# A change to a kernel

A Trainium2 kernel in raw Bass. Each change is traced through the code before it is run; then its result is given, and at the end why.

## The inputs

From the reference program:

~~~python
kernel_name = 'mk_pixart_resid_d4_seqx_r8_13fe7b'
~~~

The reference program's inputs, by name, type and shape:

~~~text
x: float32 [2, 512, 128]
ctx_1024: float32 [2, 77, 128]
condB_tau: float32 [2]
fside_BxS2_0: float32 [2, 77]
condB_pt: float32 [2]
_lenS2: int32 [2]
L0_xcond_Wq: float32 [128, 128]
L0_xcond_bq: float32 [128]
L0_xcond_Wk: float32 [128, 128]
L0_xcond_bk: float32 [128]
L0_xcond_Wv: float32 [128, 128]
L0_xcond_bv: float32 [128]
L0_xcond_Wo: float32 [128, 128]
L0_xcond_bo: float32 [128]
L0_ffn_Wr: float32 [128, 8]
L0_ffn_W1: float32 [8, 128, 512]
L0_ffn_b1: float32 [8, 512]
L0_ffn_W2: float32 [8, 512, 128]
L0_ffn_b2: float32 [8, 128]
L1_xcond_Wq: float32 [128, 128]
L1_xcond_bq: float32 [128]
L1_xcond_Wk: float32 [128, 128]
L1_xcond_bk: float32 [128]
L1_xcond_Wv: float32 [128, 128]
L1_xcond_bv: float32 [128]
L1_xcond_Wo: float32 [128, 128]
L1_xcond_bo: float32 [128]
L1_ffn_router_w: float32 [16, 128]
L1_ffn_gate_up_proj: float32 [16, 128, 256]
L1_ffn_down_proj: float32 [16, 128, 128]
L1_ffn_shared_gate_w: float32 [512, 128]
L1_ffn_shared_up_w: float32 [512, 128]
L1_ffn_shared_down_w: float32 [128, 512]
L2_xcond_W_a: float32 [128, 128]
L2_xcond_W_c: float32 [128, 256]
L2_ffn_sg: float32 [352, 128]
L2_ffn_su: float32 [352, 128]
L2_ffn_sd: float32 [128, 352]
L2_ffn_rg: float32 [7, 352, 128]
L2_ffn_ru: float32 [7, 352, 128]
L2_ffn_rd: float32 [7, 128, 352]
L2_ffn_wr: float32 [7, 128]
L2_ffn_rb: float32 [7]
L3_xcond_Wq: float32 [128, 128]
L3_xcond_bq: float32 [128]
L3_xcond_Wk: float32 [128, 128]
L3_xcond_bk: float32 [128]
L3_xcond_Wv: float32 [128, 128]
L3_xcond_bv: float32 [128]
L3_xcond_Wo: float32 [128, 128]
L3_xcond_bo: float32 [128]
L3_ffn_wqkv: float32 [2, 128, 1536]
L3_ffn_q_scale: float32 [2, 64]
L3_ffn_k_scale: float32 [2, 64]
L3_ffn_wo: float32 [2, 512, 128]
L3_ffn_ln_g: float32 [2, 128]
L3_ffn_ln_b: float32 [2, 128]
L3_ffn_w1: float32 [2, 128, 682]
L3_ffn_b1: float32 [2, 682]
L3_ffn_w2: float32 [2, 341, 128]
L3_ffn_b2: float32 [2, 128]
~~~

## The kernel

This version passes the check below. Parts that the changes do not touch are left out, as marked.

~~~python
from contextlib import ExitStack
import numpy as np
import concourse.bass as bass
from concourse import mybir
F32 = mybir.dt.float32
F32R = mybir.dt.float32r
BF16 = mybir.dt.bfloat16
U32 = mybir.dt.uint32
I32 = mybir.dt.int32
ACT = mybir.ActivationFunctionType
ALU = mybir.AluOpType
AX = mybir.AxisListType
P = 128
B = 2
S = 512
T = B * S
NT = T // P
HT = NT // B
L = 77
EPS = 1e-5
H = 16
DK = P // H
G = 4
HG = H // G
GW = HG * L
NC = -(-H * L // P)
VW = H * (DK + 1)
VG = B * NC // 4
RING = 3
WMAX = 1088
UB = 4
LH = 8
LD = 64
INNER = LH * LD
WIN = 64
QK_SCALE = 8.0
DEPTH = 2
CH3 = 3
L3W = 3 * INNER + 4 * P + 2 * CH3 * P + CH3 * P
C_ID = 0
C_KM = C_ID + P
C_DM = C_KM + HG
C_VM = C_DM + 2
C_IO = C_VM + B * NC * H
C_SH = C_IO + L + 1
C_SE = C_SH + P
C_MS = C_SE + P
NCONST = C_MS + P + WIN
V_BQ = 0
V_BK = V_BQ + 3 * G
V_BV = V_BK + 3 * G
V_B1 = V_BV + 3
V_B2 = V_B1 + 32
V_LG = V_B2 + 8
V_LB = V_LG + DEPTH
# ... lines 56 to 58 left out
V_TAU = V_B23 + DEPTH
V_DEL = V_TAU + B * L
V_PT = V_DEL + B * L
V_RB = V_PT + B
V_QS = V_RB + 8
NVEC = V_QS + DEPTH * 4 * LD
NROW = 3 * P
MOE = ("gelu", "top1", "top2")
def moe_plan():
    plans = []
    first = 0
    for kind, experts, chunks in (("gelu", 8, 4), ("top1", 4 + 16, 1), ("top2", 8, 3)):
        units = [(e, b, c) for e in range(experts) for b in range(B) for c in range(chunks)]
        plans.append(dict(kind=kind, experts=experts, chunks=chunks, first=first, units=units))
        first += experts
    return plans, first
class Count:
    def __init__(self, engine, semaphore):
        self.engine, self.semaphore, self.value = engine, semaphore, 0
    def done(self, instruction):
        self.value += 1
        instruction.then_inc(self.semaphore, 1)
    def wait(self):
        self.engine.wait_ge(self.semaphore, self.value)
def build(nc, d, out, stages):
    plans, n_ring = moe_plan()
    ctx = ExitStack()
    with ctx:
        def sb(name, shape, dt=F32, where=None):
            return (where or ctx).enter_context(nc.sbuf_tensor(name, shape, dt))
        def sem(name):
            return ctx.enter_context(nc.semaphore(name))
        ps = ctx.enter_context(nc.psum_tensor("ps", [P, 8, S], F32))
# ... lines 92 to 102 left out
        rstd = sb("rstd", [P, NT])
        mhalf = sb("mhalf", [P, 16])
        gate = sb("gate", [P, 3, S])
        prod = sb("prod", [P, 3, S])
# ... lines 107 to 189 left out
        kT = sb("kT", [P, 4, T], F32, late)
        qT = sb("qT", [P, 2, LH, P], F32, late)
        v_all = sb("v_all", [P, NT, INNER], F32, late)
        sq = sb("sq", [P, 2, INNER], F32, late)
        r1 = sb("r1", [P, 2, INNER], F32, late)
        r2 = sb("r2", [P, 2, INNER], F32, late)
        qk = sb("qk", [P, 2, 2, INNER], F32, late)
        ssq = sb("ssq", [P, 2, 2 * LH], F32, late)
        rn = sb("rn", [P, 2, 2 * LH], F32, late)
        rq = sb("rq", [P, 2, 2, LH], F32, late)
        mx3 = sb("mx3", [P, 2, LH], F32, late)
        nb3 = sb("nb3", [P, 2, LH], F32, late)
        sum3 = sb("sum3", [P, 2, LH], F32, late)
        rs3 = sb("rs3", [P, 2, LH], F32, late)
        p3 = sb("p3", [P, 2, 2, 2 * P], F32, late)
        pT3 = sb("pT3", [P, 2, 4, P], F32, late)
# ... lines 206 to 209 left out
        s = {n: sem(n) for n in (
# ... lines 211 to 222 left out
            "out_ps", "y_taken", "acc_added", "yT_ps",
            "w3hi_ready", "w3lo_ready", "rope_ready", "q3_ps", "k3_ps", "v3_ps", "sq_ready", "v3_ready", "rot_ready", "kr_ready",
            "ssq_ready", "qk_ready", "qkT_ps", "qkT_ready", "sim_ps", "nb_ready", "p3_ready",
            "pT3_ps", "pT3_even", "pT3_odd", "pv3_ps", "on3_ready", "o3_ps", "ohi_ready", "olo_ready", "o3_out", "x3_added",
            "shift_ps", "hF_ready", "kept", "kept_added",
        )}
        s_w = [s["ld_w0"], s["ld_w1"], s["ld_w2"]]
        ATT_HEAD = (0, 2, 6)
        MOE_HEAD = (1, 3, 5)
# ... lines 232 to 235 left out
        WIDTH = (1024, 384, 1088)
        before = {st: 2 * n for n, st in enumerate(order)}
# ... lines 238 to 246 left out
        LAG = {"gelu": 2, "top1": 3, "top2": 2, "geglu": 2}
        def half(t, b):
            return t[:, b * S:(b + 1) * S]
        def tiles(b):
            return range(HT * b, HT * (b + 1))
        def first_of_group(kind, e, c):
            return c == 0 and (kind != "top1" or e in (0, 4))
        def last_of_group(kind, chunks, e, c):
            return c == chunks - 1 and (kind != "top1" or e in (3, 19))
        def group_of(kind, e, b):
            if kind == "top1":
                return (0 if e < 4 else 2) + b
            return 2 * e + b
        def rows_of(kind, c):
            return 96 if kind == "top2" and c == 2 else P
        def hid_cols(kind, c, up):
            if kind == "gelu":
                return c * P
            if kind == "top1":
                return up * P
            return up * 352 + c * P
        def out_cols(kind, c):
            return {"gelu": 512, "top1": 256, "top2": 704}[kind] + c * P
# ... lines 270 to 306 left out
        def _(pe):
            def three(dst, a_h, a_l, b_h, b_l, start=True, stop=True):
                pe.matmul(dst, a_h, b_h, start=start, stop=False)
                pe.matmul(dst, a_l, b_h, start=False, stop=False)
                return pe.matmul(dst, a_h, b_l, start=False, stop=stop)
            def head(ln, jx):
                for b in range(B):
                    pe.wait_ge(s["xn_ready"], 2 * ln + b + 1)
                    for k, t in enumerate(tiles(b)):
                        last = pe.transpose(bank[6 + b][:, k * P:(k + 1) * P], xn[:, t, :], ident)
                    last.then_inc(s["xT_ps"], 1)
# ... lines 318 to 355 left out
                def scores(t):
                    pe.wait_ge(s["q_lo"], 8 * i + (8 if t >= HT or t == 0 else 4))
                    if t == 0:
                        pe.wait_ge(s["k_ready"], i + 1)
                        pe.wait_ge(s["pool_set"], 3 + i)
                    else:
                        pe.wait_ge(s["sub_done"], NT * i + t)
                    for g in range(G):
                        last = pe.matmul(bank[g][:, 0:GW], qs[:, g, t * P:(t + 1) * P], k_st[:, t // HT, g, :],
                                         start=True, stop=True)
                    last.then_inc(s["score_ps"], 1)
                def turn(t):
                    pe.wait_ge(s["exp_done"], NT * i + t + 1)
                    for k in range(3):
                        n = 3 * (NT * i + t) + k
                        if 3 * t + k >= 2:
                            pe.wait_ge(s["pt_ready"], n - 1)
                        for c in range(4 * k, min(4 * k + 4, NC)):
                            last = pe.transpose(bank[4 + n % 2][:, (c % 4) * P:(c % 4 + 1) * P],
                                                e_sb[:, t % 2, c * P:(c + 1) * P], ident)
                        last.then_inc(s["pt_ps"], 1)
                def values(t):
                    pe.wait_ge(s["pt_ready"], 3 * (NT * i + t) + 3)
                    if t == 0:
                        pe.wait_ge(s["v_ready"], VG * (i + 1))
                    if t > 0:
                        pe.wait_ge(s["on_ready"], NT * i + t)
                    for c in range(NC):
                        last = pe.matmul(bank[7][:, 0:VW], pT[:, t % 2, c * P:(c + 1) * P],
                                         v_bd[:, (t // HT) * NC + c, :, :].rearrange("p h d -> p (h d)"),
                                         start=(c == 0), stop=(c == NC - 1))
                    last.then_inc(s["pv_ps"], 1)
                def turn_out(b):
                    pe.wait_ge(s["on_ready"], NT * i + HT * b + HT)
                    if b == 1:
                        pe.wait_ge(s["x_added"], before[("att", i)] + 1)
                    for k, t in enumerate(tiles(b)):
                        last = pe.transpose(bank[6][:, k * P:(k + 1) * P], on[:, t, :], ident)
                    last.then_inc(s["oT_ps"], 1)
                def project(b):
                    pe.wait_ge(s["oT_lo_ready"], 2 * i + b + 1)
                    pe.wait_ge(s["brow_ready"], i + 1)
                    for k in range(HT):
                        c = slice(k * P, (k + 1) * P)
                        pe.matmul(bank[6][:, c], ones[:, :], brow[:, :], start=True, stop=False)
                        last = three(bank[6][:, c], oT_hi[:, c], oT_lo[:, c], wo_hi[:, :], wo_lo[:, :], start=False)
                    last.then_inc(s["ao_ps"], 1)
# ... lines 403 to 470 left out
                def hid_w(e, c, up):
                    slot, c0 = (p["first"] + e) % RING, hid_cols(kind, c, up)
                    w = slice(c0, c0 + rows_of(kind, c))
                    return w_hi[:, slot, w], w_lo[:, slot, w]
                def out_w(e, c, r):
                    slot, c0 = (p["first"] + e) % RING, out_cols(kind, c)
                    return w_hi[0:r, slot, c0:c0 + P], w_lo[0:r, slot, c0:c0 + P]
# ... lines 478 to 518 left out
            def local(layer):
# ... lines 520 to 543 left out
                def turn_qk(t, what):
                    if what == 0:
                        pe.wait_ge(s["qk_ready"], n0 + t + 1)
                    if 2 * t + what > 0:
                        pe.wait_ge(s["qkT_ready"], 2 * (n0 + t) + what)
                    for c in range(4):
                        last = pe.transpose(bank[5][:, c * P:(c + 1) * P], qk[:, t % 2, what, c * P:(c + 1) * P], ident)
                    last.then_inc(s["qkT_ps"], 1)
                def sim(q):
                    t, pair = divmod(q, 4)
                    w = P + (WIN if t % HT else 0)
                    g = 4 * n0 + q
                    if pair == 0:
                        pe.wait_ge(s["qkT_ready"], 2 * (n0 + t) + 2)
                    if q >= 2:
                        pe.wait_ge(s["p3_ready"], g - 1)
                    for hh in range(2):
                        dst = bank[q % 2][:, hh * 192:hh * 192 + w]
                        pe.matmul(dst, ident_b[:, :], mask[:, P + WIN - w:P + WIN], start=True, stop=False)
                        last = pe.matmul(dst, qT[:, t % 2, 2 * pair + hh, :], kT[:, pair, (t + 1) * P - w:(t + 1) * P],
                                         start=False, stop=True)
                    last.then_inc(s["sim_ps"], 1)
                def turn_p(q):
                    t, pair = divmod(q, 4)
                    g = 4 * n0 + q
                    pe.wait_ge(s["p3_ready"], g + 1)
                    if q >= 2:
                        pe.wait_ge(s["pT3_odd" if q % 2 else "pT3_even"], g // 2)
                    for hh in range(2):
                        for blk in range(0 if t % HT else 1, 2):
                            k = 2 * hh + blk
                            last = pe.transpose(bank[2 + q % 2][:, k * P:(k + 1) * P],
                                                p3[:, q % 2, hh, blk * P:(blk + 1) * P], ident)
                    last.then_inc(s["pT3_ps"], 1)
                def pv(q):
                    t, pair = divmod(q, 4)
                    g = 4 * n0 + q
                    pe.wait_ge(s["pT3_odd" if q % 2 else "pT3_even"], g // 2 + 1)
                    pe.wait_ge(s["v3_ready"], n0 + t + 1)
                    if pair == 0 and t > 0:
                        pe.wait_ge(s["on3_ready"], n0 + t)
                    for hh in range(2):
                        h = 2 * pair + hh
                        blks = range(0 if t % HT else 1, 2)
                        for blk in blks:
# ... lines 589 to 600 left out
                for q in range(4 * NT):
                    t, pair = divmod(q, 4)
                    if pair < 2 and t + 1 < NT:
                        turn_qk(t + 1, pair)
                    if pair < 3 and t + 2 < NT:
                        proj(t + 2, pair)
                    turn_p(q)
                    if q + 2 < 4 * NT:
# ... lines 609 to 614 left out
                def out3(t):
                    pe.wait_ge(s["olo_ready"], n0 + t + 1)
                    if t >= 4:
                        pe.wait_ge(s["x3_added"], n0 + t - 3)
                    for c in range(4):
                        w = slice(3 * INNER + c * P, 3 * INNER + (c + 1) * P)
                        cc = slice(c * P, (c + 1) * P)
                        last = three(bank[4 + t % 4][:, 0:P], o_hi[:, t % 2, cc], o_lo[:, t % 2, cc],
                                     w3_hi[:, w], w3_lo[:, w], start=(c == 0), stop=(c == 3))
                    last.then_inc(s["o3_out"], 1)
# ... lines 625 to 640 left out
                def hid_w(e, c, up):
                    w0 = 4 * INNER + ((1 - up) * CH3 + c) * P
                    return w3_hi[:, w0:w0 + P], w3_lo[:, w0:w0 + P]
                def out_w(e, c, r):
                    w0 = 4 * INNER + (2 * CH3 + c) * P
                    return w3_hi[:, w0:w0 + P], w3_lo[:, w0:w0 + P]
# ... lines 647 to 655 left out
        def _(act):
            step = Count(act, s["act_step"])
            def split_w(n):
                m = 0 if n < 8 else 1 if n < 28 else 2
                act.wait_ge(s_w[n % RING], 16 * (n // RING + 1))
                if n >= RING:
                    act.wait_ge(s["out_ps"], units_through[n - RING])
                act.activation(w_hi[:, n % RING, 0:WIDTH[m]], w_raw[:, n % RING, 0:WIDTH[m]], ACT.Copy)\
                    .then_inc(s["whi_ready"], 1)
            def head(jx):
                for b in range(B):
                    act.wait_ge(s["xT_ps"], 2 * jx + b + 1)
                    act.activation(half(x_hi, b), bank[6 + b], ACT.Copy).then_inc(s["xhi_ready"], 1)
# ... lines 669 to 677 left out
                def out_hi(b):
                    act.wait_ge(s["oT_ps"], 2 * i + b + 1)
                    if b == 1:
                        act.wait_ge(s["ao_ps"], 2 * i + 1)
                    act.activation(oT_hi[:, :], bank[6], ACT.Copy).then_inc(s["oT_hi_ready"], 1)
# ... lines 683 to 740 left out
            def routed(m):
                head(MOE_HEAD[m])
                act.wait_ge(s["rt_sub"], m + 1)
                if m == 1:
                    act.activation(sm[:, 0, :], m8[:, :, 0], ACT.Exp, scale=-1.0).then_inc(s["rt_exp"], 1)
                else:
                    ne = 8 if m == 0 else 7
                    act.activation(lg[:, :, 0:ne], lg[:, :, 0:ne], ACT.Exp).then_inc(s["rt_exp"], 1)
                feed_forward(plans[m]["kind"], m, plans[m]["units"])
# ... lines 750 to 763 left out
            def split_w3(layer, part):
                w = (slice(0, 3 * INNER), slice(3 * INNER, L3W))[part]
                act.wait_ge(s["ld_w3"], 32 * (layer + 1))
                if layer == 1 and part == 1:
                    act.wait_ge(s["out_ps"], unit_base[4])
                act.activation(w3_hi[:, w], w3_raw[:, w], ACT.Copy).then_inc(s["w3hi_ready"], 1)
            def local(layer):
# ... lines 771 to 782 left out
                def square(t, what):
                    act.wait_ge(s[("q3_ps", "k3_ps")[what]], n0 + t + 1)
                    if t > 0 and what == 0:
                        act.wait_ge(s["ssq_ready"], n0 + t)
                    act.activation(sq[:, what, :], bank[6 + what], ACT.Square).then_inc(s["sq_ready"], 1)
                def take_v(t):
                    act.wait_ge(s["v3_ps"], n0 + t + 1)
                    act.activation(v_all[:, t, :], bank[6], ACT.Copy).then_inc(s["v3_ready"], 1)
                def take_qk(t, what):
                    act.wait_ge(s["qkT_ps"], 2 * (n0 + t) + what + 1)
                    src = bank[5].rearrange("p (c n) -> p c n", c=4)
                    if what:
                        act.activation(kT[:, :, t * P:(t + 1) * P], src, ACT.Copy).then_inc(s["qkT_ready"], 1)
                        return
                    if t == 0:
                        act.wait_ge(s["pool_set"], 6)
                    act.activation(qT[0:LD, t % 2, 0:LH:2, :], src[0:LD], ACT.Copy)
                    act.activation(qT[LD:P, t % 2, 1:LH:2, :], src[LD:P], ACT.Copy).then_inc(s["qkT_ready"], 1)
                def exps(q):
                    t, pair = divmod(q, 4)
                    w = P + (WIN if t % HT else 0)
                    g = 4 * n0 + q
# ... lines 805 to 807 left out
                    for hh in range(2):
                        h = 2 * pair + hh
                        last = act.activation(p3[:, q % 2, hh, 2 * P - w:2 * P], bank[q % 2][:, hh * 192:hh * 192 + w],
                                              ACT.Exp, bias=nb3[:, t % 2, h:h + 1], scale=rq[:, t % 2, 0, h:h + 1],
                                              accum_out=sum3[:, t % 2, h:h + 1])
                    last.then_inc(s["p3_ready"], 1)
                def take_p(q):
                    t = q // 4
                    act.wait_ge(s["pT3_ps"], 4 * n0 + q + 1)
                    if q >= 2:
                        act.wait_ge(s["pv3_ps"], 4 * n0 + q - 1)
                    blk = slice(0 if t % HT else 1, 2)
                    src = bank[3].rearrange("p (h k n) -> p h k n", h=2, k=2)[:, :, blk, :]
                    act.activation(pT3[:, 1, :, :].rearrange("p (h k) n -> p h k n", h=2)[:, :, blk, :], src, ACT.Copy)\
                        .then_inc(s["pT3_odd"], 1)
# ... lines 823 to 826 left out
                take_qk(0, 0)
                take_qk(0, 1)
                for q in range(4 * NT):
                    t, pair = divmod(q, 4)
                    exps(q)
                    if q and q % 2 == 0:
                        take_p(q - 1)
                    if pair < 2 and t + 1 < NT:
                        take_qk(t + 1, pair)
                    if pair < 2 and t + 2 < NT:
                        square(t + 2, pair)
                    if pair == 2 and t + 2 < NT:
                        take_v(t + 2)
                take_p(4 * NT - 1)
                if layer == 0 and ("loc", 1) in order:
                    split_w3(1, 0)
                for t in range(NT):
                    act.wait_ge(s["o3_ps"], n0 + t + 1)
                    if t >= 2:
                        act.wait_ge(s["o3_out"], n0 + t - 1)
                    act.activation(o_hi[:, t % 2, :], bank[t % 4], ACT.Copy).then_inc(s["ohi_ready"], 1)
                for b in range(B):
                    act.wait_ge(s["xT_ps"], 2 * jf + b + 1)
                    act.activation(ytmp[:, b, :], bank[6 + b], ACT.Identity, bias=vec[:, V_LB + layer:V_LB + layer + 1],
                                   scale=vec[:, V_LG + layer:V_LG + layer + 1]).then_inc(s["hF_ready"], 1)
                    act.wait_ge(s["hF_ready"], 2 * layer + b + 1)
                    act.activation(half(x_hi, b), ytmp[:, b, :], ACT.Copy).then_inc(s["xhi_ready"], 1)
                feed_forward("geglu", m, [(0, b, c) for b in range(B) for c in range(CH3)])
            if n_ring:
                split_w(0)
            for what, i in order:
                {"att": attention, "moe": routed, "l2x": lambda i: l2_attention(), "loc": local}[what](i)
                if (what, i) == ("att", 0):
                    act.wait_ge(s["gauss_d2"], 1)
                    act.activation(gauss[:, :, :], gauss[:, :, :], ACT.Exp, scale=-1.0 / 128.0)\
                        .then_inc(s["gauss_ready"], 1)
        @block.gpsimd
        def _(pool):
            step = Count(pool, s["pool_step"])
            def split_w(n):
                m = 0 if n < 8 else 1 if n < 28 else 2
                pool.wait_ge(s["whi_ready"], n + 1)
                w = slice(0, WIDTH[m])
                pool.tensor_tensor(w_lo[:, n % RING, w], w_raw[:, n % RING, w], w_hi[:, n % RING, w].bitcast(F32),
                                   ALU.subtract).then_inc(s["wlo_ready"], 1)
            def norm(ln):
                for b in range(B):
                    pool.wait_ge(s["ve_ready"], 2 * ln + b + 1)
                    pool.tensor_tensor(rstd[:, HT * b:HT * b + HT], ve[:, HT * b:HT * b + HT], mhalf[:, 0:HT], ALU.pow)\
                        .then_inc(s["rstd_ready"], 1)
            def attention(i):
                if i > 0:
                    pool.wait_ge(s["x_added"], before[("att", i)])
                step.done(pool.memset(e_sb[:, :, H * L:NC * P], 0.0))
                step.wait()
                pool.memset(qs[96:P, :, :].bitcast(F32), 1.0).then_inc(s["pool_set"], 1)
                pool.wait_ge(s["pool_set"], 3 + i)
                norm(ATT_HEAD[i])
            def routed(m):
                p = plans[m]
                kind, gb, cb = p["kind"], group_base[m], cb_base[m]
                norm(MOE_HEAD[m])
                skip = {"gelu": 0, "top1": 4, "top2": 1}[kind]
                def weights_of(e):
                    w = e - skip
                    if w == 0:
                        pool.wait_ge(s["ld_row"], 64 * (m + 1))
                    if w >= 2:
                        if kind == "top1":
                            pool.wait_ge(s["scaled"], 2 * (w - 1))
                        else:
                            pool.wait_ge(s["y_taken"], gb + 2 * (e - 1))
                    pool.wait_ge(s["wlo_ready"], min(p["first"] + max(e - 1, 0) + 2, n_ring))
                    if kind != "top1" and e >= 3:
                        pool.wait_ge(s["acc_added"], 14 * (m // 2) + 2 * (e - 2))
                    pool.partition_broadcast(cB[:, w % 2, :], crow[32 * (w % 4):32 * (w % 4) + 1, w // 4, :], P)\
                        .then_inc(s["cb_ready"], 1)
                    pool.wait_ge(s["cb_ready"], cb + w + 1)
                def add(e, b):
                    pool.wait_ge(s["y_taken"], gb + 2 * e + b + 1)
                    pool.tensor_tensor(half(acc, b), half(acc, b), ytmp[:, b, :], ALU.add).then_inc(s["acc_added"], 1)
                for e in range(p["experts"]):
                    if p["first"] + e + 1 < n_ring:
                        split_w(p["first"] + e + 1)
                    if e == 0 and skip == 0:
                        weights_of(0)
                    if kind != "top1" and e - 1 >= 1:
                        add(e - 1, 0)
                        add(e - 1, 1)
                    if e + 1 >= skip and e + 1 < p["experts"]:
                        weights_of(e + 1)
                if kind != "top1":
                    add(p["experts"] - 1, 0)
                    add(p["experts"] - 1, 1)
            def split_w3(layer, part):
                w = (slice(0, 3 * INNER), slice(3 * INNER, L3W))[part]
                pool.wait_ge(s["w3hi_ready"], 2 * layer + part + 1)
                pool.tensor_tensor(w3_lo[:, w], w3_raw[:, w], w3_hi[:, w].bitcast(F32), ALU.subtract)\
                    .then_inc(s["w3lo_ready"], 1)
            def local(layer):
                n0 = NT * layer
                if layer == 0:
                    pool.wait_ge(s["x_added"], before[("loc", 0)])
                    norm(7)
                    step.done(pool.memset(p3[:, :, :, 0:WIN], 0.0))
                    step.wait()
                    pool.memset(qT[:, :, :, :], 0.0).then_inc(s["pool_set"], 1)
                    split_w3(0, 0)
                for t in range(NT):
                    n = n0 + t
                    pool.wait_ge(s["kr_ready"], n + 1)
                    if t >= 2:
                        pool.wait_ge(s["qkT_ps"], 2 * n - 2)
                    pool.tensor_tensor(qk[:, t % 2, :, :], r1[:, :, :], r2[:, :, :], ALU.add)
                    pool.wait_ge(s["ssq_ready"], n + 1)
                    step.done(pool.tensor_tensor(rn[:, t % 2, :], ssq[:, t % 2, :], mhalf[:, 0:2 * LH], ALU.pow))
                    step.wait()
                    k = qk[:, t % 2, 1, :].rearrange("p (h d) -> p h d", h=LH)
                    pool.tensor_tensor(k, k, rn[:, t % 2, LH:2 * LH].unsqueeze(2).to_broadcast([P, LH, LD]), ALU.mult)\
                        .then_inc(s["qk_ready"], 1)
                    if t == 1:
                        split_w3(layer, 1)
                if layer == 0 and ("loc", 1) in order:
                    split_w3(1, 0)
                norm(8 + layer)
                if layer == 1:
                    pool.wait_ge(s["xn_ready"], 2 * 9 + 2)
                    pool.wait_ge(s["kept"], 1)
                    pool.tensor_tensor(x[:, :, :], x[:, :, :], kept[:, :, :], ALU.add).then_inc(s["kept_added"], 1)
            pool.memset(mhalf[:, :], -0.5).then_inc(s["pool_set"], 1)
            pool.memset(ones[:, :], 1.0).then_inc(s["pool_set"], 1)
            if n_ring:
                split_w(0)
            for what, i in order:
                {"att": attention, "moe": routed, "l2x": lambda i: norm(L2_HEAD), "loc": local}[what](i)
        @block.vector
        def _(dve):
            step = Count(dve, s["dve_step"])
            def then(instruction):
                step.done(instruction)
                step.wait()
            def split_low(dst, full, upper):
                return dve.tensor_tensor(dst, full, upper.bitcast(F32), ALU.subtract)
            def statistics(b):
                for t in tiles(b):
                    last = dve.bn_stats(stats[:, t, 0:6], x[:, t, :])
                then(last)
            def head(ln, jx, shifted=False):
                for b in range(B):
                    ts = slice(HT * b, HT * b + HT)
                    if shifted:
                        dve.wait_ge(s["shift_ps"], 2 * (ln - 8) + b + 1)
                        for k, t in enumerate(tiles(b)):
                            dve.bn_stats(stats[:, t, 0:6], x[:, t, 0:64])
                            last = dve.bn_stats(stats[:, t, 6:12], bank[b][:, 64 * k:64 * k + 64])
                        then(last)
                    else:
                        statistics(b)
                    for t in tiles(b):
                        last = dve.bn_aggr(mv[:, t, :], stats[:, t, 0:12 if shifted else 6])
                    then(last)
                    dve.tensor_scalar(ve[:, ts], mv[:, ts, 1], EPS, None, ALU.add).then_inc(s["ve_ready"], 1)
                for b in range(B):
                    dve.wait_ge(s["rstd_ready"], 2 * ln + b + 1)
                    for k, t in enumerate(tiles(b)):
                        if shifted:
                            dve.tensor_scalar(xn[:, t, 0:64], x[:, t, 0:64], mv[:, t, 0:1], rstd[:, t:t + 1],
                                              ALU.subtract, ALU.mult)
                            last = dve.tensor_scalar(xn[:, t, 64:P], bank[b][:, 64 * k:64 * k + 64], mv[:, t, 0:1],
                                                     rstd[:, t:t + 1], ALU.subtract, ALU.mult)
                        else:
                            last = dve.tensor_scalar(xn[:, t, :], x[:, t, :], mv[:, t, 0:1], rstd[:, t:t + 1],
                                                     ALU.subtract, ALU.mult)
                    last.then_inc(s["xn_ready"], 1)
                for b in range(B):
                    dve.wait_ge(s["xhi_ready"], 2 * jx + b + 1)
                    full = ytmp[:, b, :] if shifted else bank[6 + b]
                    split_low(half(x_lo, b), full, half(x_hi, b)).then_inc(s["xlo_ready"], 1)
            def x_tiles(b):
                return x[:, HT * b:HT * b + HT, :].rearrange("p t d -> p (t d)")
            def attention(i):
                w = aw[:, i, :]
                dve.wait_ge(s["ld_aw" if i == 0 else "ld_aw_more"], 16)
                dve.tensor_copy(wq_hi[:, :], w[:, 0:384])
                then(dve.tensor_copy(wo_hi[:, :], w[:, 896:1024]))
                split_low(wq_lo[:, :], w[:, 0:384], wq_hi[:, :])
                split_low(wo_lo[:, :], w[:, 896:1024], wo_hi[:, :]).then_inc(s["wsplit"], 1)
                dve.wait_ge(s["k_ps"], i + 1)
                for g in range(G):
                    last = dve.scalar_tensor_tensor(
                        out=k_f[:, g, :], in0=bank[4 + g // 3][0:96, (g % 3) * B * L:(g % 3 + 1) * B * L],
                        scalar=vec[0:96, V_BK + G * i + g:V_BK + G * i + g + 1], in1=tau_s[0:96, :],
                        op0=ALU.add, op1=ALU.mult)
                then(last)
                then(dve.tensor_copy(k_x[:, :, :], k_f[:, :, :]))
                then(split_low(k_x[32:64, :, :], k_f[32:64, :, :], k_x[32:64, :, :]))
                for g in range(G):
                    src = k_x[:, g, :].bitcast(F32).rearrange("p (b k) -> p b k", b=B)
                    last = dve.tensor_tensor(
                        k_st[0:96, :, g, :].rearrange("p b (j k) -> p b j k", j=HG),
                        src.unsqueeze(2).to_broadcast([96, B, HG, L]),
                        cst[0:96, C_KM:C_KM + HG].unsqueeze(1).unsqueeze(3).to_broadcast([96, B, HG, L]), ALU.mult)
                last.then_inc(s["k_ready"], 1)
                for vg in range(VG):
                    dve.wait_ge(s["v_ps"], VG * i + vg + 1)
                    src = bank[(6, 7, 4, 5, 6)[vg]].rearrange("p (c h d) -> p c h d", c=4, h=H)
                    m = cst[:, C_VM + 4 * vg * H:C_VM + 4 * (vg + 1) * H].rearrange("p (c h) -> p c h", c=4)
                    for q in range(4):
                        last = dve.tensor_tensor(v_bd[:, 4 * vg + q, :, 0:DK], src[:, q, :, :],
                                                 m[:, q, :].unsqueeze(2).to_broadcast([P, H, DK]), ALU.mult)
                    last.then_inc(s["v_ready"], 1)
                dve.wait_ge(s["brow_ps"], i + 1)
                dve.tensor_tensor(brow[:, :], bank[7][0:1, 0:P], rows[0:1, i * P:(i + 1) * P], ALU.add)\
                    .then_inc(s["brow_ready"], 1)
                head(ATT_HEAD[i], ATT_HEAD[i])
                for n in range(2 * G):
                    b, g = divmod(n, G)
                    dve.wait_ge(s["q_hi"], 8 * i + n + 1)
                    q = half(qs[64:96, g, :], b)
                    dve.scalar_tensor_tensor(out=q, in0=bank[g][64:96, :], scalar=vec[64:96, V_BQ + G * i + g:V_BQ + G * i + g + 1],
                                             in1=q.bitcast(F32), op0=ALU.add, op1=ALU.subtract).then_inc(s["q_lo"], 1)
                def maximum(t):
                    n = NT * i + t
                    sp_ = ps[:, 0:4, 0:GW].rearrange("p g (j k) -> p g j k", j=HG)
                    m = mx[:, t % 2, :].rearrange("p (g j) -> p g j", g=G)
                    dve.wait_ge(s["score_ps"], n + 1)
                    then(dve.tensor_reduce(m, sp_, AX.X, ALU.max))
                    if t >= 2:
                        dve.wait_ge(s["pt_ps"], 3 * (n - 1))
                    dve.tensor_tensor(e_sb[:, t % 2, 0:H * L].rearrange("p (g j k) -> p g j k", g=G, j=HG), sp_,
                                      m.unsqueeze(3).to_broadcast([P, G, HG, L]), ALU.subtract).then_inc(s["sub_done"], 1)
                def normalise(t):
                    dve.wait_ge(s["pv_ps"], NT * i + t + 1)
                    o = bank[7][:, 0:VW].rearrange("p (h d) -> p h d", h=H)
                    then(dve.reciprocal(rsum[:, t % 2, :], o[:, :, DK]))
                    dve.tensor_tensor(on[:, t, :].rearrange("p (h d) -> p h d", h=H), o[:, :, 0:DK],
                                      rsum[:, t % 2, :].unsqueeze(2).to_broadcast([P, H, DK]), ALU.mult)\
                        .then_inc(s["on_ready"], 1)
                def out_lo(b):
                    dve.wait_ge(s["oT_hi_ready"], 2 * i + b + 1)
                    split_low(oT_lo[:, :], bank[6], oT_hi[:, :]).then_inc(s["oT_lo_ready"], 1)
                def add(b):
                    dve.wait_ge(s["ao_ps"], 2 * i + b + 1)
                    dve.tensor_tensor(x_tiles(b), x_tiles(b), bank[6], ALU.add).then_inc(s["x_added"], 1)
# ... lines 1071 to 1085 left out
                def lower(u, full):
                    r = rows_of(kind, units[u][2])
                    k = (ub + u) % UB
                    split_low(a_lo[0:r, k, :], full[0:r, (ub + u) % 3, :], a_hi[0:r, k, :]).then_inc(s["alo_ready"], 1)
# ... lines 1090 to 1199 left out
                        .then_inc(s["cw_ready"], 1)
                else:
                    then(dve.tensor_tensor(sel[:, 0, :, 0:cols], sel[:, 0, :, 0:cols], sel[:, 1, :, 0:cols], ALU.add))
                    then(dve.tensor_tensor(cw[:, :, 0:cols], sel[:, 0, :, 0:cols], pr[:, :, 0:cols], ALU.mult))
                    then(dve.tensor_reduce(sm[:, 0, :], cw[:, :, 0:cols], AX.X, ALU.add))
                    then(dve.reciprocal(sm[:, 1, :], sm[:, 0, :]))
                    dve.tensor_tensor(cw[:, :, 0:cols], cw[:, :, 0:cols], every(sm[:, 1, :], cols), ALU.mult)\
                        .then_inc(s["cw_ready"], 1)
            def routed(m):
                p = plans[m]
                head(MOE_HEAD[m], MOE_HEAD[m])
                route(m)
                feed_forward(p["kind"], m, p["units"], p["chunks"])
                for b in range(B):
                    dve.wait_ge(s["yT_ps"], 2 * m + b + 1)
                    i_ = dve.tensor_tensor(x_tiles(b), x_tiles(b), bank[2 + b], ALU.add)
                    if m == 1:
                        then(i_)
                        for k, t in enumerate(tiles(b)):
                            i_ = dve.scalar_tensor_tensor(out=x[:, t, :], in0=bank[4 + b][:, k * P:(k + 1) * P],
                                                          scalar=sm[:, 2, t:t + 1], in1=x[:, t, :], op0=ALU.mult, op1=ALU.add)
                    i_.then_inc(s["x_added"], 1)
                dve.wait_ge(s["x_added"], before[("moe", m)] + 2)
            def l2_attention():
                dve.wait_ge(s["ld_l2"], 48)
                dve.memset(m_hi[:, :, L:78].bitcast(F32), 0.0)
                dve.memset(m_lo[:, :, L:78].bitcast(F32), 0.0)
                dve.wait_ge(s["m_ps"], 1)
                m_ps = bank[4][:, 0:B * L].rearrange("p (b k) -> p b k", b=B)
                dve.tensor_copy(m_hi[:, :, 0:L], m_ps)
                then(dve.tensor_copy(wc_hi[:, :], l2w[:, P:3 * P]))
                split_low(wc_lo[:, :], l2w[:, P:3 * P], wc_hi[:, :])
                split_low(m_lo[:, :, 0:L], m_ps, m_hi[:, :, 0:L]).then_inc(s["m_ready"], 1)
                head(L2_HEAD, L2_HEAD)
                every = lambda v: v.unsqueeze(2).to_broadcast([P, HT, L])
                row = lambda v: v.unsqueeze(1).to_broadcast([P, HT, L])
                for b in range(B):
                    ts = slice(HT * b, HT * b + HT)
                    z = sc[:, ts, :]
                    dve.wait_ge(s["s_ps"], b + 1)
                    src = bank[b][:, 0:HT * 78].rearrange("p (t k) -> p t k", t=HT)[:, :, 0:L]
                    then(dve.tensor_tensor(z, src, row(valid[:, b, :]), ALU.mult))
                    then(dve.tensor_tensor(z, z, row(neg[:, b, :]), ALU.add))
                    then(dve.tensor_reduce(l2m[:, 0, ts], z, AX.X, ALU.max))
                    dve.tensor_tensor(z, z, every(l2m[:, 0, ts]), ALU.subtract).then_inc(s["s_sub"], 1)
                dve.wait_ge(s["gauss_ready"], 1)
                for b in range(B):
                    ts = slice(HT * b, HT * b + HT)
                    z, z2 = sc[:, ts, :], sc2[:, ts, :]
                    dve.wait_ge(s["s_exp"], b + 1)
                    then(dve.tensor_reduce(l2m[:, 1, ts], z, AX.X, ALU.add))
                    then(dve.reciprocal(l2m[:, 2, ts], l2m[:, 1, ts]))
                    then(dve.tensor_tensor(z2, z, every(l2m[:, 2, ts]), ALU.mult))
                    dve.tensor_tensor(z2, z2, row(gauss[:, b, :]), ALU.mult).then_inc(s["al_ready"], 1)
                for b in range(B):
                    dve.wait_ge(s["chi_ready"], b + 1)
                    split_low(c_lo[:, b, :], bank[4 + b], c_hi[:, b, :]).then_inc(s["clo_ready"], 1)
                for b in range(B):
                    dve.wait_ge(s["tanh_ready"], b + 1)
                    dve.tensor_tensor(x_tiles(b), x_tiles(b), th[:, b, :], ALU.add).then_inc(s["x_added"], 1)
                dve.wait_ge(s["x_added"], before[("l2x", 0)] + 2)
            def local(layer):
                m, ja, jf = 3 + layer, 7 + 2 * layer, 8 + 2 * layer
                n0 = NT * layer
                if layer == 0:
                    for b in range(B):
                        statistics(b)
                        for t in tiles(b):
                            last = dve.bn_aggr(mv[:, t, :], stats[:, t, 0:6])
                        then(last)
                        dve.tensor_scalar(ve[:, HT * b:HT * b + HT], mv[:, HT * b:HT * b + HT, 1], EPS, None, ALU.add)\
                            .then_inc(s["ve_ready"], 1)
                    dve.tensor_copy(ident_b[:, :], ident)
                    dve.tensor_copy(mask[:, :], cst[:, C_MS:C_MS + P + WIN])
                    dve.wait_ge(s["ld_rope"], 16)
                if layer == 0:
                    dve.wait_ge(s["kept"], 1)
                    for b in range(B):
                        dve.wait_ge(s["rstd_ready"], 2 * 7 + b + 1)
                        for t in tiles(b):
                            last = dve.tensor_scalar(x[:, t, :], x[:, t, :], mv[:, t, 0:1], rstd[:, t:t + 1],
                                                     ALU.subtract, ALU.mult)
                        last.then_inc(s["xn_ready"], 1)
                for k in range(4):
                    v = V_QS + (4 * layer + k) * LD
                    last = dve.tensor_tensor(rope[:, k, :, :], rope_raw[:, k, :, :],
                                             vec[:, v:v + LD].unsqueeze(1).to_broadcast([P, HT, LD]), ALU.mult)
                then(last)
                for b in range(B):
                    c0 = b * S
                    dve.memset(x_hi[64:P, c0:c0 + 1].bitcast(F32), 0.0)
                    dve.memset(x_lo[64:P, c0:c0 + 1].bitcast(F32), 0.0)
                    dve.wait_ge(s["xhi_ready"], 2 * ja + b + 1)
                    split_low(x_lo[0:64, c0:c0 + S], bank[6 + b][0:64, :], x_hi[0:64, c0:c0 + S])
                    split_low(x_lo[64:P, c0 + 1:c0 + S], bank[6 + b][64:P, 0:S - 1], x_hi[64:P, c0 + 1:c0 + S])\
                        .then_inc(s["xlo_ready"], 1)
                def rotate(t, what):
                    dve.wait_ge(s["sq_ready"], 2 * (n0 + t) + what + 1)
                    if what == 0 and t > 0:
                        dve.wait_ge(s["qk_ready"], n0 + t)
                    src = bank[6 + what].rearrange("p (h d) -> p h d", h=LH)
                    swapped = bank[6 + what].rearrange("p (h a d) -> p h a d", h=LH, a=2)[:, :, ::-1, :]
                    c, sn = rope[:, 2 * what, t % HT, :], rope[:, 2 * what + 1, t % HT, :]
                    dve.tensor_tensor(r1[:, what, :].rearrange("p (h d) -> p h d", h=LH), src,
                                      c.unsqueeze(1).to_broadcast([P, LH, LD]), ALU.mult)
                    dve.tensor_tensor(r2[:, what, :].rearrange("p (h a d) -> p h a d", h=LH, a=2), swapped,
                                      sn.rearrange("p (a d) -> p a d", a=2).unsqueeze(1).to_broadcast([P, LH, 2, LD // 2]),
                                      ALU.mult).then_inc(s[("rot_ready", "kr_ready")[what]], 1)
                def norms(t):
                    n = n0 + t
                    if t >= 1:
                        dve.wait_ge(s["qk_ready"], n)
                    then(dve.tensor_reduce(ssq[:, t % 2, :], sq[:, :, :].rearrange("p w (h d) -> p (w h) d", h=LH),
                                           AX.X, ALU.add))
                    dve.tensor_scalar(ssq[:, t % 2, :], ssq[:, t % 2, :], 1e-24, None, ALU.max).then_inc(s["ssq_ready"], 1)
                def query_scale(t):
                    dve.wait_ge(s["qk_ready"], n0 + t + 1)
                    if t >= 2:
                        dve.wait_ge(s["p3_ready"], 4 * (n0 + t) - 4)
                    dve.tensor_scalar(rq[:, t % 2, 0, :], rn[:, t % 2, 0:LH], QK_SCALE, None, ALU.mult)
                    then(dve.tensor_scalar(rq[:, t % 2, 1, :], rn[:, t % 2, 0:LH], -QK_SCALE, None, ALU.mult))
                def maximum(q):
                    t, pair = divmod(q, 4)
                    w = P + (WIN if t % HT else 0)
                    dve.wait_ge(s["sim_ps"], 4 * n0 + q + 1)
                    h = slice(2 * pair, 2 * pair + 2)
                    then(dve.tensor_reduce(mx3[:, t % 2, h],
                                           bank[q % 2][:, 0:384].rearrange("p (h k) -> p h k", h=2)[:, :, 0:w], AX.X, ALU.max))
                    dve.tensor_tensor(nb3[:, t % 2, h], mx3[:, t % 2, h], rq[:, t % 2, 1, h], ALU.mult)\
                        .then_inc(s["nb_ready"], 1)
                def normalise(t):
                    dve.wait_ge(s["pv3_ps"], 4 * (n0 + t) + 4)
                    then(dve.reciprocal(rs3[:, t % 2, :], sum3[:, t % 2, :]))
                    dve.tensor_tensor(on3[:, t, :].rearrange("p (h d) -> p h d", h=LH),
                                      bank[4].rearrange("p (h d) -> p h d", h=LH),
                                      rs3[:, t % 2, :].unsqueeze(2).to_broadcast([P, LH, LD]), ALU.mult)\
                        .then_inc(s["on3_ready"], 1)
                for t in range(2):
                    rotate(t, 0)
                    rotate(t, 1)
                    norms(t)
                query_scale(0)
                maximum(0)
                maximum(1)
                for q in range(4 * NT):
                    t, pair = divmod(q, 4)
                    if pair == 2 and t + 1 < NT:
                        query_scale(t + 1)
                    if q % 2 == 0:
                        dve.wait_ge(s["pT3_ps"], 4 * n0 + q + 1)
                        if q >= 2:
                            dve.wait_ge(s["pv3_ps"], 4 * n0 + q - 1)
                        blk = slice(0 if t % HT else 1, 2)
                        src = bank[2].rearrange("p (h k n) -> p h k n", h=2, k=2)[:, :, blk, :]
                        dve.tensor_copy(pT3[:, 0, :, :].rearrange("p (h k) n -> p h k n", h=2)[:, :, blk, :], src)\
                            .then_inc(s["pT3_even"], 1)
                    if q + 2 < 4 * NT:
                        maximum(q + 2)
                    if pair == 0 and t > 0:
                        normalise(t - 1)
                    if pair < 2 and t + 2 < NT:
                        rotate(t + 2, pair)
                    if pair == 2 and t + 2 < NT:
                        norms(t + 2)
                normalise(NT - 1)
                for t in range(NT + 1):
                    n = n0 + t
                    if t < NT:
                        dve.wait_ge(s["ohi_ready"], n + 1)
                        split_low(o_lo[:, t % 2, :], bank[t % 4], o_hi[:, t % 2, :]).then_inc(s["olo_ready"], 1)
                    if t >= 1:
                        dve.wait_ge(s["o3_out"], n)
                        dve.tensor_tensor(x[:, t - 1, :], x[:, t - 1, :], bank[4 + (t - 1) % 4][:, 0:P], ALU.add)\
                            .then_inc(s["x3_added"], 1)
                dve.wait_ge(s["x3_added"], n0 + NT)
                head(8 + layer, jf, shifted=True)
                feed_forward("geglu", m, [(0, b, c) for b in range(B) for c in range(CH3)], CH3)
                if layer == 1:
                    dve.wait_ge(s["kept_added"], 1)
                for b in range(B):
                    dve.wait_ge(s["yT_ps"], 2 * m + b + 1)
                    dve.tensor_tensor(x_tiles(b), x_tiles(b), bank[2 + b], ALU.add).then_inc(s["x_added"], 1)
                dve.wait_ge(s["x_added"], before[("loc", layer)] + 2)
            dve.wait_ge(s["ld_cst"], 32)
            isq = 1.0 / float(np.sqrt(DK))
            dve.tensor_scalar(tau_s[:, :], vec[:, V_TAU:V_TAU + B * L], isq, None, ALU.mult)
            then(dve.tensor_scalar(del_f[:, :], vec[:, V_DEL:V_DEL + B * L], isq, None, ALU.mult))
            then(dve.tensor_copy(del_h[:, :], del_f[:, :]))
            then(split_low(del_l[:, :], del_f[:, :], del_h[:, :]))
            then(dve.tensor_scalar(del_l[:, :], del_l[:, :], cst[:, C_DM + 1:C_DM + 2], None, ALU.mult))
            then(dve.scalar_tensor_tensor(out=del_x[:, :], in0=del_h[:, :].bitcast(F32), scalar=cst[:, C_DM:C_DM + 1],
                                          in1=del_l[:, :], op0=ALU.mult, op1=ALU.add))
            for b in range(B):
                dve.tensor_copy(k_st[96:P, b, :, :].rearrange("p g (j k) -> p (g j) k", j=HG),
                                del_x[96:P, b * L:(b + 1) * L].unsqueeze(1).to_broadcast([32, H, L]))
            dve.tensor_copy(v_bd[:, :, :, DK], cst[:, C_VM:C_VM + B * NC * H].rearrange("p (c h) -> p c h", h=H))
            dve.wait_ge(s["ld_x"], 16)
            for what, i in order:
                if (what, i) == ("moe", 0):
                    dve.wait_ge(s["ld_rw"], 16)
                    then(dve.tensor_copy(rw_hi[:, :], rw[:, :]))
                    split_low(rw_lo[:, :], rw[:, :], rw_hi[:, :]).then_inc(s["rw_ready"], 1)
                {"att": attention, "moe": routed, "l2x": lambda i: l2_attention(), "loc": local}[what](i)
                if what == "att" and i == 0:
                    dve.wait_ge(s["ld_l2"], 48)
                    pt, index = vec[:, V_PT:V_PT + B], cst[:, C_IO:C_IO + L]
                    dve.tensor_copy(l2s[:, 0:2], slen[:, :])
                    dve.tensor_scalar(l2s[:, 2:4], pt, 16.0, 0.0, ALU.subtract, ALU.max)
                    then(dve.tensor_scalar(l2s[:, 4:6], pt, 16.0, None, ALU.add))
                    then(dve.tensor_tensor(l2s[:, 4:6], l2s[:, 4:6], l2s[:, 0:2], ALU.min))
                    for b in range(B):
                        dve.tensor_scalar(valid[:, b, :], index, l2s[:, 2 + b:3 + b], None, ALU.is_ge)
                        dve.tensor_scalar(neg[:, b, :], index, l2s[:, 4 + b:5 + b], None, ALU.is_le)
                        last = dve.tensor_scalar(gauss[:, b, :], index, pt[:, b:b + 1], None, ALU.subtract)
                    then(last)
                    then(dve.tensor_tensor(valid[:, :, :], valid[:, :, :], neg[:, :, :], ALU.mult))
                    dve.tensor_scalar(neg[:, :, :], valid[:, :, :], 1.0, 1e9, ALU.subtract, ALU.mult)
                    dve.tensor_tensor(gauss[:, :, :], gauss[:, :, :], gauss[:, :, :], ALU.mult).then_inc(s["gauss_d2"], 1)
def constants():
    c = np.zeros((P, NCONST), np.float32)
    r = np.arange(P)
    c[r, C_ID + r] = 1.0
    for j in range(HG):
        c[:96, C_KM + j] = (r[:96] % 32) // DK == j
    c[96, C_DM] = 1.0
    c[97, C_DM + 1] = 1.0
    for k in range(B * NC):
        flat = (k % NC) * P + r
        for h in range(H):
            c[:, C_VM + k * H + h] = flat // L == h
    c[:, C_IO:C_IO + L + 1] = np.arange(L + 1)
    c[r[:-1], C_SH + r[1:]] = 1.0
    c[P - 1, C_SE] = 1.0
    i, j = r[:, None], np.arange(P + WIN)[None, :]
    c[:, C_MS:C_MS + P + WIN] = np.where((j >= i) & (j <= i + WIN), 0.0, -1e30)
    return c
def rotary():
    f = np.float32
    half_idx = np.arange(0, LD, 2, dtype=f)
    inv = (f(1.0) / f(10000.0) ** (half_idx / f(LD))).astype(f)
    t = np.arange(S, dtype=f)
    freqs = t[:, None] * inv[None, :]
    freqs = np.concatenate([freqs, freqs], -1)
    base = (half_idx + f(0.4 * LD)) / f(1.4 * LD)
    power = (t - f(S // 2)) / f(WIN // 2)
    scale = np.power(base[None, :].astype(f), power[:, None]).astype(f)
    scale = np.concatenate([scale, scale], -1)
    sign = np.concatenate([-np.ones(LD // 2, f), np.ones(LD // 2, f)])
    cos, sin = np.cos(freqs), np.sin(freqs) * sign
    tabs = np.stack([cos * scale, sin * scale, cos / scale, sin / scale]).astype(f)
    return np.ascontiguousarray(tabs.reshape(4, HT, P, LD).transpose(2, 0, 1, 3))
def lay_out(a):
    f = np.float32
    d = {"consts": constants(), "rope": rotary()}
    d["x"] = a["x"].reshape(NT, P, P).transpose(1, 0, 2)
    c = a["ctx_1024"]
    cT = c.transpose(2, 0, 1)
    d["ctxT"] = cT.reshape(P, B * L)
    rep = np.zeros((P, B, NC * P), f)
    rep[:, :, :H * L] = np.tile(cT, (1, 1, H))
    d["ctx_rep"] = rep
    d["ctx_n"] = c.transpose(1, 0, 2)
    att = ("L0", "L1", "L3")
    aw = np.zeros((P, 3, 1024), f)
    vec = np.zeros((P, NVEC), f)
    rows = np.zeros((1, NROW), f)
    def stack(w):
        return np.repeat(w.reshape(-1, G, 1, 32), 3, axis=2).reshape(-1, G * 96)
    for i, n in enumerate(att):
        g = lambda k: a[f"{n}_xcond_{k}"]
        aw[:, i, 0:384] = stack(g("Wq").T)
        aw[:, i, 384:768] = stack(g("Wk").T)
        aw[:, i, 768:896] = g("Wv").T
        aw[:, i, 896:1024] = g("Wo").T
# ... lines 1474 to 1538 left out
STAGES = 9
def kernel(**inputs):
    import concourse.bacc as bacc
    from concourse.bass_utils import run_bass_kernel_spmd
    nc = bacc.Bacc("TRN2", target_bir_lowering=False, num_devices=1)
    arrays = {f"in_{k}": v for k, v in lay_out({k: np.asarray(v) for k, v in inputs.items()}).items()}
    d = {k[3:]: nc.dram_tensor(k, v.shape, mybir.dt.from_np(v.dtype), kind="ExternalInput").ap() for k, v in arrays.items()}
    out = nc.dram_tensor("out", (P, NT, P), F32, kind="ExternalOutput").ap()
    build(nc, d, out, STAGES)
    r = run_bass_kernel_spmd(nc, [arrays], core_ids=[0])
    return np.asarray(r.results[0]["out"]).transpose(1, 0, 2).reshape(B, S, P)
~~~

## The check

Each version is built for the chip and then run in the instruction-level simulator with its race detector on. The run must end, and the outputs must be finite and agree with the reference within bounds. A version can fail by a data race, a semaphore race, a deadlock, NaN or inf, wrong values, a read of memory that it has not written, or a refusal by the build. The simulator fills memory that was never written with NaN and refuses most reads of bytes that still belong to an earlier tile. The race detector takes semaphore waits and drains, with what follows from them, as order. Queue order serves between TensorE's matmuls and transposes, except in the row-tile case below; on another engine it does not order a compute instruction's write after an earlier compute instruction's read, whatever the distance. It also counts as data races, when nothing orders them, two engines on one PSUM bank and 32-partition quadrant, reads included; two matmuls from different row tiles of one tiling mode into one bank and quadrant; and two Pool instructions in which different Q7 cores both read or both write the same 16 partitions, the cores being counted from each operand's start partition. A wait on an engine's compute instruction covers its earlier compute instructions. Most reads of SBUF or PSUM bytes last written under another tensor's name are refused, padding included.

## Change 1, to the kernel above

~~~diff
--- before.py
+++ after.py
@@ -934,12 +934,12 @@
                     split_w3(0, 0)
                 for t in range(NT):
                     n = n0 + t
+                    pool.wait_ge(s["ssq_ready"], n + 1)
+                    pool.tensor_tensor(rn[:, t % 2, :], ssq[:, t % 2, :], mhalf[:, 0:2 * LH], ALU.pow)
                     pool.wait_ge(s["kr_ready"], n + 1)
                     if t >= 2:
                         pool.wait_ge(s["qkT_ps"], 2 * n - 2)
-                    pool.tensor_tensor(qk[:, t % 2, :, :], r1[:, :, :], r2[:, :, :], ALU.add)
-                    pool.wait_ge(s["ssq_ready"], n + 1)
-                    step.done(pool.tensor_tensor(rn[:, t % 2, :], ssq[:, t % 2, :], mhalf[:, 0:2 * LH], ALU.pow))
+                    step.done(pool.tensor_tensor(qk[:, t % 2, :, :], r1[:, :, :], r2[:, :, :], ALU.add))
                     step.wait()
                     k = qk[:, t % 2, 1, :].rearrange("p (h d) -> p h d", h=LH)
                     pool.tensor_tensor(k, k, rn[:, t % 2, LH:2 * LH].unsqueeze(2).to_broadcast([P, LH, LD]), ALU.mult)\
@@ -1336,8 +1336,8 @@
                         .then_inc(s["on3_ready"], 1)
                 for t in range(2):
                     rotate(t, 0)
+                    norms(t)
                     rotate(t, 1)
-                    norms(t)
                 query_scale(0)
                 maximum(0)
                 maximum(1)
@@ -1357,10 +1357,10 @@
                         maximum(q + 2)
                     if pair == 0 and t > 0:
                         normalise(t - 1)
+                    if pair == 1 and t + 2 < NT:
+                        norms(t + 2)
                     if pair < 2 and t + 2 < NT:
                         rotate(t + 2, pair)
-                    if pair == 2 and t + 2 < NT:
-                        norms(t + 2)
                 normalise(NT - 1)
                 for t in range(NT + 1):
                     n = n0 + t
~~~

### Trace

1. Hunks in order.
 (a) Pool `local`: the `ssq_ready` wait and the `rn` pow now come before the `kr_ready` and `qkT_ps` waits and the `qk` add. `step.done` moves from the pow to the add. Touched: `ssq`, `mhalf`, `rn`, `qk`, `r1`, `r2`, semaphores `ssq_ready`, `kr_ready`, `qkT_ps`, `pool_step`.
 (b) Vector prologue, t = 0, 1: `norms(t)` moves ahead of `rotate(t, 1)`. Touched: `sq`, `ssq`, `sq_ready`, `ssq_ready`, `qk_ready`.
 (c) Vector main loop: `norms(t + 2)` moves from pair 2 to pair 1, ahead of `rotate(t + 2, 1)`. The same buffers are touched.

2. Hunk (a), does the mult still see finished `rn` and `qk`? The pow is now uncounted, the add is counted, and `step.wait()` follows the add. A wait on an engine's compute instruction covers its earlier compute instructions, so the pow is covered too. The mult on `k` then reads both safely; closed by `step.wait()`.

3. Hunk (a), can the early pow overwrite `rn[:, t % 2, :]` before its reader has finished? For t = 2 the slot is 0, with readers `query_scale(0)` on Vector and the mult of t = 0 on Pool. `query_scale(0)` ends in `then(...)`, ahead of `norms(2)` on Vector, whose `ssq_ready` increment the pow awaits. `norms(2)` also waits `qk_ready` >= n0 + 2, so both mults, t = 0 and t = 1, have finished. At t = 7, `query_scale(5)` runs at q = 18 and `norms(7)` at q = 21, which keeps the order. No fault here.

4. Hunk (a), the add: `kr_ready` >= n + 1 still stands in front of it, as does `qkT_ps` >= 2n - 2. `rotate(t, 0)` for t > 0 waits `qk_ready` >= n0 + t before it rewrites `r1`. The operands are SBUF with the same partitions, legal for Pool. The add is in order.

5. Can the new order form a cycle? Pool at t = 0 needs `ssq_ready` from `norms(0)`, then `kr_ready` from `rotate(0, 1)`. Vector issues those in that order without waiting for Pool between them, since `norms(0)` has no `qk_ready` wait. At t = 1, `rotate(1, 0)` waits `qk_ready` n0 + 1, which Pool reaches after `kr_ready` n0 + 1. No cycle shows in the printed lines; the body of `proj` is left out.

6. Hunks (b) and (c): what does `norms(t)` read? `dve.tensor_reduce(ssq[:, t % 2, :], sq[:, :, :].rearrange("p w (h d) -> p (w h) d", h=LH), ...)` reads both halves, `sq[:, 0, :]` and `sq[:, 1, :]`. ScalarE writes them in `square(t, 0)` and `square(t, 1)`, each with `.then_inc(s["sq_ready"], 1)`. The wait for both is in `rotate`: `dve.wait_ge(s["sq_ready"], 2 * (n0 + t) + what + 1)`. `norms` itself waits only `qk_ready`, and only if t >= 1.

7. First trip, layer 0, t = 0: `rotate(0, 0)` waits `sq_ready` >= 1, which `square(0, 0)` gives. `norms(0)` follows with no wait. `square(0, 1)`, the second increment, is awaited only by `rotate(0, 1)`, now behind. Does another wait cover it? Between the two there is none, and earlier Vector waits cannot depend on that square. Vector's read of `sq[:, 1, :]` and ScalarE's write of it are therefore unordered.

8. Prologue t = 1: `rotate(1, 0)` waits `sq_ready` >= 3 and `qk_ready` >= 1; `norms(1)` waits `qk_ready` >= 1 again. `qk_ready` 1 follows from the k rotation of t = 0, not from `square(1, 1)`. The same gap opens.

9. Middle trip, q = 9, t = 2, pair 1: `norms(4)` runs after `maximum(11)` and the pair-0 `rotate(4, 0)`. `sim(11)` waits `p3_ready` >= 4n0 + 10, that is `exps(9)`. ScalarE issues `square(4, 1)` after `exps(9)`, so even this chain ends before the square. `qk_ready` n0 + 4 concerns t = 3. Last trip, q = 21: `norms(7)` against `square(7, 1)` has the same shape.

10. Does the other direction hold? `square(t, 0)` waits `ssq_ready` >= n0 + t, so the write for the next token tile is held behind the previous reduction. It does nothing for `square(t, 1)` of the same t.

11. What would the read return at t = 0? If `square(0, 1)` lags, the bytes are unwritten or belong to another tensor, which would be refused. In time, `rotate(0, 0)` has two 512-element PSUM operations, and by the Trainium skill's VectorE page such operands run slowly, while ScalarE needs one 512-element activation. The square probably lands first, so the missing order itself is what surfaces.

12. Weighing: the Pool hunk holds. The Vector hunks lose the `sq_ready` wait for the k half, on every t and every schedule. An unwritten read at t = 0 is possible only if the k projection, partly left out, comes late; stale values are likewise a matter of timing. The forecast is a data race on `sq[:, 1, :]` between `square(t, 1)` and the reduction in `norms(t)`.

Verdict before the run: it fails with a data race (chance of passing: 3 in 100).

### Result

The version failed with a data race.

~~~text
RaceCondition: Single-core race (core 0)
WRITE(sq) without proper synchronization with prior op READ(sq) which is DVE instruction #994, but this WRITE is only synchronized with DVE instructions through #991.
Prior Instruction I-9391 : DVE TensorReduce out=[dt.float32@ssq_set:[[32, 128], [1, 16]]] in=[dt.float32@sq_set:[[1024, 128], [64, 16], [1, 64]]] op=AluOpType.add axis=AxisListType.X  update:S[dve_step]++1
Current Instruction I-6315 : ACT Activation wait:S[k3_ps]>=1 out=[dt.float32@sq_set+512:[[1024, 128], [1, 512]]] in=[dt.float32@ps_set+3584:[[4096, 128], [1, 512]], 0, 1, 0] func=ActivationFunctionType.Square  update:S[sq_ready]++1
~~~

## Trying a fix

Step 7 found this: DVE #994 is the `norms(0)` reduction, and I-6315, waiting `k3_ps` >= 1 and writing at +512, is `square(0, 1)`. Vector is ordered only through #991. A wait inside `norms` for both squares mends every `t` and keeps the new order.

~~~diff
--- before.py
+++ after.py
@@ -1308,4 +1308,5 @@
                 def norms(t):
                     n = n0 + t
+                    dve.wait_ge(s["sq_ready"], 2 * n + 2)
                     if t >= 1:
                         dve.wait_ge(s["qk_ready"], n)
~~~

`sq_ready` >= 2n + 2 counts `square(t, 0)` and `square(t, 1)`, so both halves are written before the reduction. The following `rotate(t, 1)` waited for that same count anyway, and `square(t, 1)` itself waits only for `k3_ps`, so no cycle shows in the printed lines. The next square still waits on `ssq_ready`. One risk remains: a left-out wait in `proj` may take `ssq_ready` as proof that `rotate(t, 1)` has released bank 7, but `kr_ready` is the likelier guard. Chance of passing: 88 in 100.

The patched version passed the check.

The pass confirms that awaiting both squares orders the reduction; the patched version was not run on a chip. The patch cures the fault and gives up only starting the reduction before the k square. "Vector is ordered only through #991" misreads the message: "this WRITE", ScalarE's, is. "The next square still waits on `ssq_ready`" holds within a layer but has an exception: `square(0, 0)` of layer 1 follows the last reduction of layer 0 without that wait, which needs `t > 0 and what == 0`. The `proj` guard was guessed from left-out lines. No run tested the Pool hunk alone.

## Why change 1 failed

The deciding rule comes from the code and the simulator's race check: a reduction over both halves of `sq` must be ordered after both squares, directly or through other waits. Before the change, `norms(t)` stood after `rotate(t, 1)`, whose wait counted the k square too.

A chip could be harmed too: the Trainium skill's architecture page says engines run in parallel and synchronize only through semaphores, so the reduction could sum bytes that the k square has not yet written.

The trace in hindsight. Steps 6 and 7 decided it.

Step 11 is false in "The square probably lands first": the message lists the reduction's read as prior and the square's write as current. Its timing argument left out that the square must first wait for `k3_ps`; the matmuls that raise it are in left-out lines, so the step was a guess. The check reported a write after a read, not a refused read.

The gaps of steps 8 and 9 at later t follow from the code but are not named by the message. The doubt about `proj` in step 5 rested on left-out lines; the patched version, which keeps the Pool reordering, ended in the simulator.

To carry over. When a read is moved ahead of another call on the same engine, list the semaphore waits inside that call and check whether the moved read relied on one of them for part of its operand, here the second half of `sq`.
